# A change to a kernel

A Trainium2 kernel in raw Bass. Each change is traced through the code before it is run; then its result is given, and at the end why.

## The inputs

From the reference program:

~~~python
kernel_name = 'mk_decoder_postln_d1_seqx_r4_4fc5f6'
~~~

The reference program's inputs, by name, type and shape:

~~~text
x: float32 [2, 512, 1024]
ctx_4096: float32 [2, 1024, 1024]
L0_attn_wq: float32 [4096, 1024]
L0_attn_wk: float32 [1024, 1024]
L0_attn_wv: float32 [1024, 1024]
L0_attn_wo: float32 [1024, 4096]
L0_xattn_x1_scale: float32 [1]
L0_xattn_x1_zp: float32 [1]
L0_xattn_x2_scale: float32 [1]
L0_xattn_x2_zp: float32 [1]
L0_ffn_w_gate: float32 [2752, 1024]
L0_ffn_w_up: float32 [2752, 1024]
L0_ffn_w_down: float32 [1024, 2752]
~~~

## The kernel

This version passes the check below. Parts that the changes do not touch are left out, as marked.

~~~python
from contextlib import ExitStack
import concourse.bass as bass
from concourse import mybir
F32 = mybir.dt.float32
F32R = mybir.dt.float32r
BF16 = mybir.dt.bfloat16
U32 = mybir.dt.uint32
U8 = mybir.dt.uint8
I32 = mybir.dt.int32
ALU = mybir.AluOpType
ACT = mybir.ActivationFunctionType
AX_X = mybir.AxisListType.X
P = 128
BATCH, SEQ, DM = 2, 512, 1024
TOK = BATCH * SEQ
TILES = TOK // P
TPB = SEQ // P
DC = DM // P
HQ, HKV, HD = 32, 8, 128
GROUP = HQ // HKV
UNITS = GROUP * BATCH
KCTX = 1024
KC = KCTX // P
FFN = 2752
FC = -(-FFN // P)
REST = FFN - (FC - 1) * P
SAMPLE = 256
HALF = 512
NH = DM // HALF
SCALE = float(HD) ** -0.5
EPS = 1e-5
MASKED = -3.0e38
ROUND = 12582912.0
QMAX = 255.0
LOW_BY_POOL = 6
CENTRE = 128.0
PA11, PS2, PA12, PS3, PS1, PA22, PS4 = range(7)
PRODUCTS = (PA11, PS2, PA12, PS3, PS1, PA22, PS4)
FIRST_ORDER = (PA11, PS1, PA12, PS2, PS3, PA22, PS4)
# ... lines 40 to 50 stand in the diff
def wait(engine, semaphore, count):
    if not isinstance(count, int) or count > 0:
        engine.wait_ge(semaphore, count)
def build(nc, x_rows, x_cols, w_att, ctx_rows, x1_scale, x1_zp, x2_scale, x2_zp, w_gu, w_down, out):
    with ExitStack() as stack:
        def sem(name):
            return stack.enter_context(nc.semaphore(name))
        at = [(nc.sbuf_base + 63) // 64 * 64]
        def place(name, shape, dtype, offset=None):
            size = 4 if dtype in (F32, F32R, U32) else 2 if dtype == BF16 else 1
            for n in shape[1:]:
                size *= n
            if offset is None:
                offset = at[0]
                at[0] += (size + 63) // 64 * 64
            return nc.alloc_sbuf_tensor_at(name, shape, dtype, offset=offset)
        at_ident = at[0]
        ident = place("ident", [P, P], F32)
        ident_bf = place("ident_bf", [P, P], BF16)
        later = place("later", [P, P], F32)
        masked = place("masked", [P, P], F32)
        upto = place("upto", [P, P], F32)
        ones_bf = place("ones_bf", [P, P], BF16)
        prm = place("prm", [P, 24], F32)
        row_max = place("row_max", [P, 2, TPB], F32)
        exp_bias = place("exp_bias", [P, 2, TPB], F32)
        row_sum = place("row_sum", [P, 2, TPB], F32)
        row_inv = place("row_inv", [P, 2, TPB], F32)
        ln = place("ln", [P, 4, 24], F32)
        shift = place("shift", [P, 2, 1], F32)
        misfits = place("misfits", [P, 3], F32)
        misfit = place("misfit", [P, 1], BF16)
        general = place("general", [P, 1], I32)
        at_resid = at[0]
        xo_h, xo_l = [None] * 7, [None] * 7
        xo_at = [0] * 7
        for i in (PS1, PA22, PS3, PS2, PA12, PS4, PA11):
            xo_at[i] = at[0]
            xo_h[i] = place(f"xo_h{i}", [P, KH, SEQ], F32R)
            xo_l[i] = place(f"xo_l{i}", [P, KH, SEQ], F32R)
        at_k = at[0]
        k_h = [place("k_h0", [P, SEQ], F32R), None]
        k_l = [place("k_l0", [P, SEQ], F32R), None]
        v_h = [place("v_h0", [P, TPB, HD], F32R), None]
        v_l = [place("v_l0", [P, TPB, HD], F32R), None]
# ... lines 96 to 219 left out
        wp_kept = [sem("wp_kept0"), sem("wp_kept1")]
# ... lines 221 to 265 left out
        sizes_ready = sem("sizes_ready")
# ... lines 267 to 270 left out
        fu_checked = sem("fu_checked")
        fu_added = sem("fu_added")
        fu_kept = [sem("fu_kept0"), sem("fu_kept1")]
# ... lines 274 to 276 left out
        u_silu = sem("u_silu")
        u_product = sem("u_product")
        u_step = sem("u_step")
        u_sized = sem("u_sized")
        u_signed = sem("u_signed")
        u_stored = sem("u_stored")
# ... lines 283 to 321 left out
        def contexts(g, j, first, last):
            if not first and not last and j in (1, 3):
# ... lines 324 to 364 left out
        def x_arrived(engine, block, c):
            if block == X11:
                engine.wait_ge(x_part[block][c], 16)
            elif block == X12:
# ... lines 369 to 403 left out
        def is_down(s):
            return s >= EARLY_GU if s < EARLY else (s - EARLY) % UNITS >= 6
        def size_of(s):
            return 2 if is_down(s) else s % 2
        def tile_of(g, s, gu, dn, gu_lead=0, lead=0):
            if s < EARLY:
                return dn[FC - EARLY_D + s - EARLY_GU + lead] if is_down(s) else gu[FC - 1 + gu_lead, s]
            j = s - EARLY
# ... lines 412 to 414 left out
        def place_of(s):
            return s % 2 + (2 if s >= EARLY else 0)
        def unit_at(s):
            return f_down[place_of(s)] if is_down(s) else f_unit[place_of(s)]
        def early_tile(n, k):
            if n < UNITS_FROM or n >= UNITS_FROM + len(EARLY_STEPS) or k not in EARLY_STEPS[n - UNITS_FROM]:
                return None
            before = EARLY_STEPS[:n - UNITS_FROM]
            return sum(len(steps) for steps in before) + EARLY_STEPS[n - UNITS_FROM].index(k)
# ... lines 424 to 428 left out
        PAIRS = FC // 2
# ... lines 430 to 442 left out
        def _(sp):
# ... lines 444 to 458 left out
            def keep(n, i):
                if i == PS3:
                    sp.wait_ge(c1_done, copy_count(n, C_11))
                    sp.dma_start(quad_rows(n, 0, 0), c_1[:, :]).then_inc(c11_kept, 16)
                if i == PS1:
                    sp.wait_ge(sums_done, corner_count(n, C_22))
                    sp.dma_start(quad_rows(n, 1, 1), c_22[:, :]).then_inc(c22_kept, 16)
                if i == PA22:
                    sp.wait_ge(sums_done, corner_count(n, C_21))
                    sp.dma_start(quad_rows(n, 1, 0), c_3[:, :]).then_inc(c21_kept, 16)
                if i == PS4:
                    sp.wait_ge(sums_done, corner_count(n, C_12))
                    sp.dma_start(quad_rows(n, 0, 1), c_2[:, :]).then_inc(c12_kept, 16)
# ... lines 472 to 496 left out
            def keep_head(g, h, e, count):
                sp.wait_ge(wp_low, count)
                sp.dma_start(wo_high[g + 1, h], plain(wp_h[e][:, :])).then_inc(wp_kept[e], 16)
                sp.dma_start(wo_low[g + 1, h], plain(wp_l[e][:, :])).then_inc(wp_kept[e], 16)
            def load_tile(g, s):
                sp.dma_start(f_raw[place_of(s)][:, :], tile_of(g, s, w_gu, w_down)).then_inc(fr_loaded[s % 2], 16)
            def keep_tile(g, s):
                n = s if g is None else g * UNITS + (s - UNITS)
                sp.wait_ge(fu_checked, n + 1)
                unit = f_down[place_of(s)][:, :] if is_down(s) else plain(f_unit[place_of(s)][:, :])
                if g is None and not is_down(s):
                    joined = u_gu[FC - 1 + 10, 0].rearrange("p (c r) -> p c r", r=P)
                    sp.dma_start(joined[:, :, s * REST:(s + 1) * REST],
                                 unit.rearrange("p (c r) -> p c r", r=P)[:, :, 0:REST]).then_inc(fu_kept[s % 2], 16)
                    return
                sp.dma_start(tile_of(g, s, u_gu, u_dn, 10, 3), unit).then_inc(fu_kept[s % 2], 16)
            def tiles_slot(g, j, first, last):
                if first:
                    if j == UNITS - 1:
                        sp.wait_ge(prod_done, last_product(PS3))
                        load_tile(1, EARLY)
                    return
                if j > 0:
                    keep_tile(g, EARLY + j - 1)
                elif not (isinstance(g, int) and g == 1):
                    keep_tile(g - 1, EARLY + UNITS - 1)
                if j + 1 < UNITS:
                    load_tile(g, EARLY + j + 1)
                elif not last:
                    load_tile(g + 1, EARLY)
# ... lines 527 to 530 left out
            def slot(g, j, first, last):
                if not (last and j + 2 >= UNITS):
                    load_query(g, j + 2)
                if first and j < 6:
                    for event in SLOT_PRODUCTS[j]:
                        keep(*late_product(event))
# ... lines 537 to 544 left out
                if first and j in (4, 5):
# ... lines 546 to 548 left out
                if first and j == 7:
                    for i, source in ((S1, x1_scale), (Z1, x1_zp), (S2, x2_scale), (Z2, x2_zp)):
                        sp.dma_start(param(i), source.rearrange("(a b) -> a b", a=1).to_broadcast([P, 1])).then_inc(prm_loaded, 16)
                if not first and j in (0, 2):
                    if last:
                        for odd in range(2):
                            load_context(2 * (HKV - 2) + j + odd, odd)
                    else:
                        load_context(g * 2 + (j // 2 - 2), j // 2)
                tiles_slot(g, j, first, last)
            sp.dma_start(a_block(0, 0, 0), w_att[0, 0][:, 0:HALF]).then_inc(first_raw[0], 16)
            for block in (X11, X12, X21, X22):
                half, b = (block == X21 or block == X22), (block == X12 or block == X22)
                for c in range(KH):
                    part = {X11: c, X12: c // 2}.get(block, 0)
                    sp.dma_start(x_raw(block, c), x_cols[half * KH + c, :, b * SEQ:(b + 1) * SEQ]).then_inc(x_part[block][part], 16)
                if block == X11:
                    sp.dma_start(raw[0][:, 1, :], w_att[1, 0]).then_inc(first_raw[1], 16)
                if block == X12:
                    sp.dma_start(a_block(0, 0, 1), w_att[0, 0][:, HALF:DM]).then_inc(first_raw[2], 16)
            load_quad(1)
            load_quad(2)
            sp.wait_ge(c1_done, 1)
            sp.dma_start(quad_rows(0, 0, 0), c_1[:, :]).then_inc(c11_kept, 16)
            sp.wait_ge(c1_done, 2)
            sp.dma_start(quad_rows(0, 1, 0), c_3[:, :]).then_inc(c21_kept, 16)
            sp.wait_ge(c1_done, 3)
            sp.dma_start(quad_rows(0, 0, 1), c_2[:, :]).then_inc(c12_kept, 16)
            sp.wait_ge(c1_done, 4)
            sp.dma_start(quad_rows(0, 1, 1), c_22[:, :]).then_inc(c22_kept, 16)
            for n in range(1, QUADS - 2):
                if n == QUADS - 4:
                    wait_kept(12)
                    for e in range(2):
                        sp.wait_ge(wp_kept[e], 32 * HQ // 2)
                    load_key(0, 0)
                    load_query(0, 0)
                    load_value(0, 0)
                load_quad(n + 2)
                if n == QUADS - 3:
                    load_query(0, 1)
                head = 2 * (n - HEADS_FROM)
                if n == 1:
                    for e in range(2):
                        load_head(0, e, e, None)
                    for i, source in enumerate((w_gu[0, 0], w_gu[0, 1], w_down[0])):
                        sp.dma_start(sample[:, i, :], source[0:1, 0:SAMPLE].to_broadcast([P, SAMPLE])).then_inc(sample_loaded, 16)
                if n == UNITS_FROM:
                    for s in range(2):
# ... lines 598 to 608 stand in the diff
                        if head + 2 < HQ:
                            load_head((head + 2) // GROUP, (head + 2) % GROUP + e, e, None)
            keep_tile(None, EARLY - 1)
            for j in range(UNITS):
                slot(0, j, True, False)
            wait_kept(QUADS)
            for j in range(UNITS):
                slot(1, j, False, False)
            with sp.Fori(2, HKV - 1) as g:
                for j in range(UNITS):
                    slot(g, j, False, False)
            for j in range(UNITS):
                slot(HKV - 1, j, False, True)
            def load_units(c, k, before):
                if before is not None:
                    sp.wait_ge(u_done, before)
                for i in range(2):
                    sp.dma_start(plain(w_h[:, 2 * k + i, :]), u_gu[c + 10, i]).then_inc(u_loaded[k], 16)
            def load_down(c):
                sp.dma_start(d_unit[:, c, :], u_dn[c + 3]).then_inc(ud_loaded, 16)
            keep_tile(HKV - 1, EARLY + UNITS - 1)
            sp.wait_ge(wo_done, OUT_BLOCKS)
            for e in range(2):
                sp.wait_ge(fu_kept[e], 16 * U_TILES // 2)
            path = choose(sp)
            with sp.If(path == 0):
                for k in range(2):
                    load_units(k, k, None)
                sp.wait_ge(cross_done, TILES)
                sp.wait_ge(x1_columns, TILES)
                load_units(2, 0, 3)
                load_units(3, 1, 4)
                with sp.Fori(1, PAIRS - 2) as pair:
                    for k in range(2):
                        load_units(pair * 2 + (2 + k), k, pair * 4 + (2 + 2 * k))
                        load_down(pair * 2 + (k - 2))
                load_units(FC - 2, 0, (PAIRS - 2) * 4 + 2)
                load_down(FC - 6)
                sp.wait_ge(u_done, (PAIRS - 2) * 4 + 4)
                sp.dma_start(plain(w_h[:, 2, :]), u_gu[FC - 1 + 10, 0]).then_inc(u_loaded[1], 16)
                for c in range(FC - 5, FC - 1):
                    load_down(c)
                sp.dma_start(d_unit[P - REST:P, FC - 1, :], u_dn[FC - 1 + 3][0:REST, :]).then_inc(ud_loaded, 16)
                sp.dma_start(d_unit[0:P - REST, FC - 1, :], u_dn[FC - 1 + 3][REST:P, :]).then_inc(ud_loaded, 16)
# ... lines 653 to 679 left out
        def _(pe):
# ... lines 681 to 805 left out
            def slot_of(g, j, first, last):
                early = first and j < 6
                scores(g, j)
                if early:
                    for event in SLOT_PRODUCTS[j]:
# ... lines 811 to 813 left out
                if not first or j >= 2:
                    values(g, j - 2)
                if not first or j >= 1:
# ... lines 817 to 887 left out
            with pe.Fori(1, HQ // 4 + 1) as r:
# ... lines 889 to 891 left out
            for n in range(HQ // 2 + HEADS_FROM, QUADS - 2):
# ... lines 893 to 917 left out
            def joined_products(m):
                i, b = unit_of(m, True)
                pe.wait_ge(u_loaded[1], (PAIRS - 1) * 32 + 16)
                pe.wait_ge(u_product, (PAIRS - 1) * 4 + m - 3)
# ... lines 922 to 945 left out
            def unit_down(t, k, first):
                pe.wait_ge(lhs_ready, t + 1)
                if first:
                    pe.wait_ge(u_product, 2 * FC)
                for half in range(NH):
                    if not first:
# ... lines 952 to 988 left out
            with pe.If(path == 0):
# ... lines 990 to 1003 left out
                with pe.Fori(1, PAIRS - 1) as pair:
                    for m in range(4):
                        unit_products(pair, m, False)
                for m in range(4):
                    if m % 2 == 0:
                        unit_products(PAIRS - 1, m, True)
# ... lines 1010 to 1020 left out
            with pe.Else():
# ... lines 1022 to 1030 left out
                with pe.Fori(1, PAIRS) as pair:
# ... lines 1032 to 1043 left out
        def _(act):
# ... lines 1045 to 1089 left out
            def value_high(g, b):
                act.wait_ge(vt_done, g * BATCH + (b + 1))
                wait(act, pv_done, g * UNITS + (b - 1) * GROUP)
                act.activation(v_h[b][:, :, :], qt(turn_ps), ACT.Copy).then_inc(v_high, 1)
            def copy_current(g, j):
                n = g * UNITS + j
                act.wait_ge(scores_done, n + 1)
                wait(act, pt_done, n - 1)
                act.activation(prob[:, j % 2, 1:TPB, :], score_ps[:, 1:TPB, P:2 * P], ACT.Copy).then_inc(cur_copied, 1)
            def exponentials(g, j):
                par = j % 2
                act.wait_ge(bias_ready, g * UNITS + (j + 1))
                for a in range(TPB):
                    last = act.activation(prob[:, par, a, :], prob[:, par, a, :], ACT.Exp,
                                          bias=exp_bias[:, par, a:a + 1], scale=SCALE,
                                          accum_out=row_sum[:, par, a:a + 1])
                last.then_inc(exp_done, 1)
            def probs_high(g, j):
                n = g * UNITS + j
                act.wait_ge(pt_done, n + 1)
                wait(act, p_masked, n)
                act.activation(pt_h[:, :, :], qt(turn_ps), ACT.Copy).then_inc(p_high, 1)
            def sums_high(g, j):
                n = g * UNITS + j
                par, b, h = unit(j)
                act.wait_ge(pv_done, n + 1)
                if h == 0:
                    if isinstance(g, int) and g == 0:
                        act.wait_ge(prod_done, last_product((PA11, PS4)[b]))
                    else:
                        act.wait_ge(wo_done, g * 16 + (j // GROUP - 1) * 8)
                act.activation(o_h[b][:, h, :], o_ps, ACT.Copy).then_inc(o_high, 1)
            def head_high(n, e):
                act.wait_ge(wp_loaded[e], n * 16 + (16 - HEADS_FROM * 16))
                if isinstance(n, int):
                    if n == HEADS_FROM:
                        act.wait_ge(prod_done, 8)
                    else:
                        act.wait_ge(wp_kept[e], (n - HEADS_FROM) * 32)
                else:
                    act.wait_ge(wp_kept[e], n * 32 - HEADS_FROM * 32)
                act.activation(wp_h[e][:, :], wp_raw[e][:, :], ACT.Copy).then_inc(wp_high, 1)
            def make_tile(g, s):
                e = s % 2
# ... lines 1134 to 1139 stand in the diff
                act.activation(ctx_raw[:, odd, :], ctx_raw[:, odd, :], ACT.Relu,
                               bias=param(Z2), scale=param(R2)).then_inc(ctx_scaled, 1)
            def quantise_context(k, odd):
                act.wait_ge(ctx_rounded, k + 1)
                act.activation(ctx_q[:, k if isinstance(k, int) else bass.ds(k, 1), :], ctx_raw[:, odd, :], ACT.Identity,
                               bias=param(UNROUND)).then_inc(ctx_quant, 1)
            def slot_of(g, j, first, last):
                events = SLOT_PRODUCTS[j] if first and j < 6 else ()
                def late(event):
                    n, i = late_product(event)
                    behind(n, i, n + 1, (n + 1) // 2, (n + 1) % 2, n + 1 < QUADS)
                copy_current(g, j)
                if not (last and j == UNITS - 1):
                    query_high(g, j + 1)
                for k, odd, loads in contexts(g, j - 1, first, last):
                    quantise_context(k, odd)
                for event in events[:1]:
                    late(event)
                exponentials(g, j)
                for event in events[1:]:
# ... lines 1160 to 1165 stand in the diff
                    if first and j == 2:
                        act.wait_ge(w_low, block_count(QUADS - 2, PS4))
                    key_high(g, j // GROUP + 1)
                if j % GROUP == 0:
                    value_high(g, j // GROUP)
                for k, odd, loads in contexts(g, j, first, last):
                    act.wait_ge(prm_ready, 1)
                    scale_context(k, odd, loads)
                if not first:
                    make_tile(g, EARLY + j)
            plain_block(PA11, 0, 0, 0)
            for c in range(KH):
                x_split(X11, c)
            plain_block(PS1, 1, 0, 1)
            for c in range(KH):
                x_split(X12, c)
            plain_block(PA12, 0, 1, 2)
            plain_block(PA22, 1, 1, 1)
            for block in (X21, X22):
                for c in range(KH):
                    x_split(block, c)
            for c in range(KH):
                x_sum_split(PS1, c)
            block_high(1, 0, 1, PA11)
            plain_copy(0, 0, c_1)
            block_high(1, 0, 1, PS1)
            plain_copy(1, 7, c_3)
            plain_copy(2, 1, c_2)
            block_high(1, 0, 1, PA12)
            block_high(1, 0, 1, PS2)
            plain_copy(3, 6, c_22)
            for c in range(KH):
                x_sum_split(PS2, c)
            first_sum(1)
            block_high(1, 0, 1, PS3)
            for c in range(KH):
                x_sum_split(PS3, c)
            block_high(1, 0, 1, PA22)
            for c in range(KH):
                x_sum_split(PA22, c)
            block_high(1, 0, 1, PS4)
            block_high(2, 1, 0, PA11)
            for i in PRODUCTS[1:]:
                behind(1, i, 2, 1, 0, True)
            with act.Fori(1, HQ // 4 + 1) as r:
                for odd in range(2):
                    for i in PRODUCTS:
# ... lines 1213 to 1221 stand in the diff
                    if early_tile(n, k) is not None:
                        make_tile(None, early_tile(n, k))
            for n in range(QUADS - 4, QUADS - 2):
                for k, i in enumerate(PRODUCTS):
                    behind(n, i, n + 1, (n + 1) // 2, (n + 1) % 2, True)
                    if early_tile(n, k) is not None:
                        make_tile(None, early_tile(n, k))
# ... lines 1229 to 1237 stand in the diff
                for j in range(UNITS):
                    slot_of(g, j, False, False)
            for j in range(UNITS):
                slot_of(HKV - 1, j, False, True)
            def root(k, t):
                act.wait_ge(ln_var[k], t + 1)
                act.activation(ln_of(k, t)[:, 15:16], ln_of(k, t)[:, 14:15], ACT.Sqrt).then_inc(ln_root[k], 1)
            def normed(k, t):
                act.wait_ge(ln_scale[k], t + 1)
                act.activation(resid[:, t, :], resid[:, t, :], ACT.Identity, bias=ln_of(k, t)[:, 20:21],
                               scale=ln_of(k, t)[:, 19:20]).then_inc(ln_done[k], 1)
            def scale_rows(t):
                act.wait_ge(ln_done[0], t + 1)
                if t == 0:
                    act.wait_ge(misfit_row, 1)
                    for e in range(2):
                        act.wait_ge(fu_kept[e], 16 * U_TILES // 2)
                wait(act, x_quant, t - 1)
                act.activation(x_scaled[:, t % 2, :], resid[:, t, :], ACT.Relu,
                               bias=param(Z1), scale=param(R1)).then_inc(x_scaled_done, 1)
            def copy_turned(t):
                act.wait_ge(xq_turned, t + 1)
                wait(act, cross_done, t - 1)
                act.activation(x_qt[:, t % 2], bank(4).bitcast(BF16).rearrange("p (c q) -> p c q", c=DC),
                               ACT.Copy).then_inc(xq_ready, 1)
            def row_shift(t):
                act.wait_ge(rows_summed, t + 1)
                wait(act, x1_moved, t - 1)
                act.activation(shift[:, t % 2, :], bank(5)[:, 0:1], ACT.Copy, scale=param(NZ2S)).then_inc(shift_ready, 1)
            def columns_high(t):
                act.wait_ge(x2_turned, t + 1)
                if t == 0:
                    act.wait_ge(ctx_quant, BATCH * KC)
                act.activation(xt_h[:, :, t * P:(t + 1) * P], ps[:, 2:4, :].rearrange("p a (c q) -> p (a c) q", q=P),
                               ACT.Copy)
            def columns_whole(t):
                wait(act, x2_low, t)
                act.activation(x2_whole[:, :, :], ps[:, 2:4, :].rearrange("p a (c q) -> p (a c) q", q=P),
                               ACT.Copy).then_inc(x2_copied, 1)
            def slot(i):
                if 4 <= i < TILES + 4:
                    root(1, i - 4)
                if 1 <= i < TILES + 1:
                    normed(0, i - 1)
                if 5 <= i < TILES + 5:
                    columns_high(i - 5)
                if 3 <= i < TILES + 3:
                    row_shift(i - 3)
                if 1 <= i < TILES + 1:
                    scale_rows(i - 1)
                if 2 <= i < TILES + 2:
                    copy_turned(i - 2)
                if 5 <= i < TILES + 5:
                    columns_whole(i - 5)
                if i < TILES:
                    root(0, i)
                if 4 <= i < TILES + 4:
                    normed(1, i - 4)
            g = HKV - 1
            sums_high(g, 6)
            probs_high(g, 7)
            slot(0)
            sums_high(g, 7)
            for i in range(1, TILES + 5):
                slot(i)
            def unit_silu(pair, m, joined):
                n = pair * 4 + m
                act.wait_ge(u_done, n + 1)
                wait(act, u_product, n - 1)
                if isinstance(n, int) and n == 0:
                    act.wait_ge(x_quant, TILES)
                    act.wait_ge(xq_turned, TILES)
                if joined:
                    act.activation(u_act[P - REST:P, 1, :], bank(U_BANK[m])[0:REST, :], ACT.Silu,
                                   scale=param(SIZE_G128)[0:REST, :]).then_inc(u_silu, 1)
                    return
                act.activation(u_act[:, m % 2, :], bank(U_BANK[m]), ACT.Silu, scale=param(SIZE_G128)).then_inc(u_silu, 1)
            def unit_size(pair, m):
                act.wait_ge(u_product, pair * 4 + (m + 1))
                act.activation(u_size[:, m % 2, :], u_val[:, m % 2, :], ACT.Abs).then_inc(u_sized, 1)
            def unit_store(pair, m, by_batch):
                i, b = unit_of(m, by_batch)
# ... lines 1320 to 1341 stand in the diff
                               scale=-1.0).then_inc(lhs_ready, 1)
            def unit_out(t, half):
                n = t * NH + half
                act.wait_ge(y_done, n + 1)
                wait(act, y_added2, n - 1)
                values = bank(U_BANK[t % 2] + half)
                act.activation(y_size[:, half, :], values, ACT.Abs, scale=param(SIZE_D128))
                act.activation(y_sign[:, half, :], values, ACT.Sign).then_inc(y_read, 1)
            def gate_act(pair, m):
                n = pair * 4 + m
                act.wait_ge(gu_done, n + 1)
                wait(act, v_done, n - 1)
                act.activation(silu[:, m % 2, :], bank(2 * m), ACT.Silu, scale=1.0 / 128.0).then_inc(silu_done, 1)
                act.wait_ge(bounded, n + 1)
                i, b = m % 2, m // 2
                act.activation(inter[:, pair * 2 + i, b * SEQ:(b + 1) * SEQ], act_i[:, m % 2, :], ACT.Relu,
                               bias=param(TOP), scale=-1.0).then_inc(inter_done, 1)
            def gate_act_pair(pair, last):
                for m in range(4):
                    gate_act(pair, m)
                    if m >= 2 and not last:
                        for i in range(2):
                            act.wait_ge(f_loaded[i], pair * 32 + (32 + 16 * (m - 2) + 16))
                            act.activation(w_h[:, 2 * (m - 2) + i, :], w_raw[:, i, :], ACT.Copy).then_inc(f_high, 1)
            def down_high(part, c, i, slot, fresh):
                n = c + part * FC
                act.wait_ge(d_loaded[i], (c - i) * 8 + (part * FC * 8 + 16))
                if fresh and part == 0:
                    act.wait_ge(gu_done, 2 * FC - 1 + c // 2)
                elif fresh and c == 3:
                    act.wait_ge(down_done, TPB)
                elif fresh:
                    act.wait_ge(d_used, FC - 3 + c)
                else:
                    act.wait_ge(d_used, c + (part * (FC - 1) - 3))
                act.activation(w_h[:, slot, :], w_raw[:, i, :], ACT.Copy).then_inc(d_high, 1)
                if part == 0 and fresh:
                    act.wait_ge(inter_done, 2 * FC)
                act.activation(xt_h[:, slot, 0:SEQ], inter[:, c, part * SEQ:(part + 1) * SEQ], ACT.Identity,
                               bias=param(TOP128), scale=-128.0).then_inc(inter_ready, 1)
            def copy_left(part, t):
                act.wait_ge(down_done, part * TPB + t + 1)
                if part == 1 and t == 0:
                    act.wait_ge(g_done, TPB)
                act.activation(dn_v[:, t, 0:HALF], bank(t * NH), ACT.Copy).then_inc(dn_left, 1)
            def general_root(n):
                act.wait_ge(g_var, n + 1)
# ... lines 1389 to 1400 stand in the diff
                        root(2, t - 1)
                    unit_out(t, 1)
                    if t + 2 < TILES:
                        stage(t + 2)
                    if t > 0:
                        normed(2, t - 1)
                root(2, TILES - 1)
            with act.Else():
                act.wait_ge(wo_done, OUT_BLOCKS)
                for c in range(2):
                    for i in range(2):
                        act.wait_ge(f_loaded[i], c * 16 + 16)
                        act.activation(w_h[:, 2 * c + i, :], w_raw[:, i, :], ACT.Copy).then_inc(f_high, 1)
                gate_act_pair(0, False)
                with act.Fori(1, FC // 2 - 1) as pair:
                    gate_act_pair(pair, False)
                gate_act_pair(FC // 2 - 1, True)
                for part in range(2):
                    off = part * (FC % 4)
                    for c in range(4):
                        if part == 1 and c == 3:
                            for t in range(TPB):
                                copy_left(0, t)
                        down_high(part, c, c % 2, (c + off) % 4, True)
                    with act.Fori(0, DN_TURNS) as r:
                        for k in range(4):
                            down_high(part, r * 4 + (4 + k), k % 2, (k + off) % 4, False)
                        if part == 1:
                            general_root(r)
                    for c in range(FC - 2, FC):
                        down_high(part, c, c % 2, (c + off) % 4, False)
                for t in range(TPB):
                    copy_left(1, t)
                for t in range(TPB):
                    general_root(TPB + t)
        @block.gpsimd
        def _(pool):
            pool.memset(ident[:, :], 0.0).then_inc(consts, 1)
            pool.memset(later[:, :], 1.0).then_inc(consts, 1)
            pool.memset(ones_bf[:, :], 1.0).then_inc(consts, 1)
            pool.memset(masked[:, :], 0.0).then_inc(consts, 1)
            pool.memset(upto[:, :], 1.0).then_inc(consts, 1)
            pool.wait_ge(consts, 5)
            pool.affine_select(out=ident[:, :], in_=ident[:, :], compare_op=ALU.not_equal, fill=1.0, base=0,
# ... lines 1445 to 1489 left out
            def slot_of(g, j, first, last):
                events = SLOT_PRODUCTS[j] if first and j < 6 else ()
# ... lines 1492 to 1497 left out
                if not first or j >= 1:
# ... lines 1499 to 1509 left out
            with pool.Fori(1, HQ // 4 + 1) as r:
# ... lines 1511 to 1515 left out
            for n in range(HQ // 2 + HEADS_FROM, QUADS - 4):
# ... lines 1517 to 1571 left out
            with pool.If(path != 0):
                pool.wait_ge(cross_done, TILES)
                with pool.Fori(0, PAIRS) as pair:
# ... lines 1575 to 1586 left out
        def _(dve):
# ... lines 1588 to 1698 left out
            def find_sizes():
# ... lines 1700 to 1708 left out
                dve.tensor_scalar(param(SIZE_D128), param(SIZE_D), 128.0, None, ALU.mult).then_inc(sizes_ready, 1)
            def add_misfits(n, s):
                dve.wait_ge(fu_checked, n + 1)
                wait(dve, fu_added, n)
                dve.tensor_tensor(misfits[:, 0:1], misfits[:, 0:1], misfits[:, 1 + s % 2:2 + s % 2], ALU.add).then_inc(fu_added, 1)
            def check_tile(g, s):
# ... lines 1715 to 1720 left out
                dve.scalar_tensor_tensor(out=raw, in0=unit, scalar=param(SIZE_G + size_of(s)), in1=raw, op0=ALU.mult,
                                         op1=ALU.not_equal, accum_out=misfits[:, 1 + s % 2:2 + s % 2]).then_inc(fu_checked, 1)
# ... lines 1723 to 1726 left out
            def slot_of(g, j, first, last):
                events = SLOT_PRODUCTS[j] if first and j < 6 else ()
# ... lines 1729 to 1736 left out
                if not first and j > 0:
                    check_tile(g, EARLY + j - 1)
# ... lines 1739 to 1741 left out
                if not first or j >= 2:
                    sums_low(g, j - 2)
                if not first or j >= 1:
# ... lines 1745 to 1749 left out
                if not first and j == UNITS - 1:
                    check_tile(g, EARLY + j)
                for k, odd, loads in contexts(g, j, first, last):
# ... lines 1753 to 1778 left out
            with dve.Fori(1, HQ // 4 + 1) as r:
# ... lines 1780 to 1789 left out
            check_tile(None, EARLY - 1)
# ... lines 1791 to 1885 left out
                        add_half(i + 2, half)
                    if half == 0:
                        ln_link(0, i - 1, 4)
                ln_link(1, i - 4, 0)
                if i < TILES:
                    dve.wait_ge(y_added, TILE_ADDED[i])
                ln_half(0, i, 0)
                ln_link(1, i - 4, 1)
                ln_half(0, i, 1)
                ln_link(1, i - 4, 2)
                ln_variance(0, i)
                ln_link(1, i - 4, 3)
                ln_link(1, i - 4, 4)
                if 1 <= i < TILES + 1:
                    round_rows(i - 1)
                if LOW_BY_POOL + 5 <= i < TILES + 5:
                    columns_low(i - 5)
            dve.wait_ge(fu_checked, U_TILES)
            dve.wait_ge(fu_added, U_TILES - 1)
            dve.tensor_reduce(misfit[:, :], misfits[:, :], AX_X, ALU.max).then_inc(misfit_row, 1)
            g = HKV - 1
            for half in range(NH):
                add_half(2, half)
            sums_low(g, 6)
            probs_low(g, 7)
            context_sums(0)
            slot(0)
            for half in range(NH):
                add_half(3, half)
            sums_low(g, 7)
            for i in range(1, 4):
                slot(i)
            for i in range(4, TILES + 5):
                slot(i)
            def size(dst, value):
                return dve.scalar_tensor_tensor(out=dst, in0=value, scalar=-1.0, in1=value, op0=ALU.mult, op1=ALU.max)
            def rounded_up(dst, rounded, sizes):
                return dve.scalar_tensor_tensor(out=dst, in0=rounded, scalar=ROUND, in1=sizes, op0=ALU.subtract, op1=ALU.is_gt)
            def integer_part(dst, rounded, up):
                return dve.scalar_tensor_tensor(out=dst, in0=rounded, scalar=ROUND, in1=up, op0=ALU.subtract, op1=ALU.subtract)
            def with_sign(dst, sizes, signed):
                return dve.scalar_tensor_tensor(out=dst.bitcast(U32), in0=signed.bitcast(U32), scalar=0x80000000,
                                                in1=sizes.bitcast(U32), op0=ALU.bitwise_and, op1=ALU.bitwise_or)
            def unit_product(pair, m, joined):
# ... lines 1930 to 1935 stand in the diff
                    return
                dve.scalar_tensor_tensor(out=u_val[:, m % 2, :], in0=bank(U_BANK[m] + 1), scalar=param(SIZE_U),
                                         in1=u_act[:, m % 2, :], op0=ALU.mult, op1=ALU.mult).then_inc(u_product, 1)
            def unit_truncate(pair, m):
                n = pair * 4 + m
                sizes = u_size[:, m % 2, :]
                def then(k, instruction):
                    instruction.then_inc(u_step, 1)
                    dve.wait_ge(u_step, n * U_STEPS + k)
                dve.wait_ge(u_sized, n + 1)
                then(1, dve.tensor_scalar(u_round[:, :], sizes, 128.0, ROUND, ALU.min, ALU.add))
                then(2, rounded_up(sizes, u_round[:, :], sizes))
                then(3, integer_part(sizes, u_round[:, :], sizes))
                with_sign(sizes, sizes, u_val[:, m % 2, :]).then_inc(u_signed, 1)
            def unit_pair(pair, first, last):
                for m in range(4):
                    unit_product(pair, m, last and m % 2 == 1)
                    if m > 0 and not (last and m == 2):
                        unit_truncate(pair, m - 1)
                    if m == 0 and not first:
                        unit_truncate(pair - 1, 3)
                    if last and m == 1:
                        unit_truncate(pair, 1)
            Y_STEPS = 4
            def unit_finish(t, half):
                n = t * NH + half
                cols = slice(half * HALF, (half + 1) * HALF)
                sizes, rounded, whole = y_size[:, half, :], y_round[:, half, :], y_int[:, half, :]
                def then(k, instruction):
                    instruction.then_inc(y_step, 1)
                    if half == 0:
                        ln_link(2, t - 1, k - 1)
                    dve.wait_ge(y_step, n * Y_STEPS + k)
                dve.wait_ge(y_read, n + 1)
                then(1, dve.tensor_scalar(rounded, sizes, 128.0, ROUND, ALU.min, ALU.add))
                then(2, rounded_up(whole, rounded, sizes))
                then(3, integer_part(whole, rounded, whole))
                then(4, dve.tensor_tensor(whole, whole, y_sign[:, half, :], ALU.mult))
                dve.scalar_tensor_tensor(out=resid[:, t, cols], in0=whole, scalar=127.0, in1=resid[:, t, cols],
                                         op0=ALU.min, op1=ALU.add).then_inc(y_added2, 1)
                if half == 0:
                    ln_link(2, t - 1, Y_STEPS)
                dve.wait_ge(y_added2, n + 1)
                ln_half(2, t, half)
# ... lines 1980 to 2030 left out
            with dve.If(path == 0):
                unit_pair(0, True, False)
                with dve.Fori(1, PAIRS - 1) as pair:
                    unit_pair(pair, False, False)
                unit_pair(PAIRS - 1, False, True)
                unit_truncate(PAIRS - 1, 3)
# ... lines 2037 to 2094 left out
~~~

## The check

Each version is built for the chip and then run in the instruction-level simulator with its race detector on. The run must end, and the outputs must be finite and agree with the reference within bounds. A version can fail by a data race, a semaphore race, a deadlock, NaN or inf, wrong values, a read of memory that it has not written, or a refusal by the build. The simulator fills memory that was never written with NaN and refuses most reads of bytes that still belong to an earlier tile.

## Change 1, to the kernel above

~~~diff
--- before.py
+++ after.py
@@ -40,11 +40,11 @@
 OPENS = (PA11, PS2, PS1, PA22)
 QUADS = (HQ + 2 * HKV) // 2
 KH = DC // 2
-SLOT_PRODUCTS = ((0, 1, 2), (3, 4, 5), (6, 7, 8), (9, 10, 11), (12,), (13,))
+SLOT_PRODUCTS = ((0, 1, 2), (3, 4), (5, 6, 7), (8, 9), (10, 11), (12, 13))
 PLAIN_BLOCKS = (PA11, PS1, PA12, PA22)
 HEADS_FROM = 2
 UNITS_FROM = HQ // 2 + HEADS_FROM
-EARLY_STEPS = (0, 3, 6), (2, 5), (1, 4), (0, 3, 6)
+EARLY_STEPS = (2, 5), (1, 4), (0, 3, 6), (2, 4, 6)
 EARLY_GU, EARLY_D = 2, 8
 EARLY = EARLY_GU + EARLY_D
 U_TILES = 3 * FC
@@ -598,11 +598,11 @@
                         load_tile(None, s)
                 for k, i in enumerate(PRODUCTS):
                     s = early_tile(n, k)
+                    keep(n, i)
                     if s is not None and s >= 1:
                         keep_tile(None, s - 1)
                         if s + 1 < EARLY:
                             load_tile(None, s + 1)
-                    keep(n, i)
                     if 0 <= head < HQ and i in (PS3, PS4):
                         e = int(i == PS4)
                         keep_head(head // GROUP, head % GROUP + e, e, head + e + 1)
@@ -1134,6 +1134,9 @@
                 n = s // 2 if g is None else g * (UNITS // 2) + (s // 2 - UNITS // 2)
                 act.wait_ge(fr_loaded[e], n * 16 + 16)
                 wait(act, fu_kept[e], n * 16)
+                if s == 0:
+                    act.wait_ge(sizes_ready, 1)
+                    act.wait_ge(wp_kept[1], 16 * HQ)
                 act.activation(unit_at(s)[:, :], f_raw[place_of(s)][:, :], ACT.Copy, scale=param(INV_G + size_of(s))).then_inc(fu_made, 1)
             def scale_context(k, odd, loads):
                 act.wait_ge(ctx_loaded[odd], loads * 16)
@@ -1160,6 +1163,9 @@
                     late(event)
                 if not first or j >= 2:
                     sums_high(g, j - 2)
+                if first and j == 1:
+                    act.wait_ge(fu_checked, EARLY)
+                    act.wait_ge(fu_kept[1], 16 * EARLY // 2)
                 if not first or j >= 1:
                     probs_high(g, j - 1)
                 if j % GROUP == 2 and not (last and j > GROUP):
@@ -1213,9 +1219,6 @@
                         behind(r * 2 + odd, i, r * 2 + (odd + 1), r + odd, 1 - odd, True)
                         if i in (PS2, PA22):
                             head_high(r * 2 + odd, int(i == PA22))
-            act.wait_ge(sizes_ready, 1)
-            for e in range(2):
-                act.wait_ge(wp_kept[e], 16 * HQ)
             for n in range(UNITS_FROM, QUADS - 4):
                 for k, i in enumerate(PRODUCTS):
                     behind(n, i, n + 1, (n + 1) // 2, (n + 1) % 2, True)
@@ -1229,9 +1232,7 @@
                 if n == QUADS - 4:
                     key_high(0, 0)
                     query_high(0, 0)
-            act.wait_ge(fu_checked, EARLY)
-            for e in range(2):
-                act.wait_ge(fu_kept[e], 16 * EARLY // 2)
+            act.wait_ge(fu_kept[0], 16 * EARLY // 2)
             for j in range(UNITS):
                 slot_of(0, j, True, False)
             with act.Fori(1, HKV - 1) as g:
@@ -1320,22 +1321,38 @@
                 act.wait_ge(u_signed, pair * 4 + (m + 1))
                 act.activation(inter[:, pair * 2 + i, b * SEQ:(b + 1) * SEQ], u_size[:, m % 2, :], ACT.Relu,
                                bias=param(TOP), scale=-1.0).then_inc(u_stored, 1)
-            def unit_pair(pair, first, last):
+            def unit_pair(pair, first):
                 for m in range(4):
-                    unit_silu(pair, m, last and m % 2 == 1)
+                    unit_silu(pair, m, False)
                     unit_size(pair, m)
-                    if m > 0 and not (last and m == 2):
-                        unit_store(pair, m - 1, first or last)
-                    if m == 0 and not first:
+                    if m > 0:
+                        unit_store(pair, m - 1, first)
+                    elif not first:
                         unit_store(pair - 1, 3, False)
-                    if last and m == 1:
-                        unit_store(pair, 1, True)
-                        stage(0)
+            def last_pair():
+                pair = PAIRS - 1
+                unit_silu(pair, 0, False)
+                unit_size(pair, 0)
+                unit_silu(pair, 1, True)
+                unit_store(pair - 1, 3, False)
+                act.wait_ge(u_stored, pair * 4)
+                unit_size(pair, 1)
+                unit_store(pair, 0, True)
+                unit_store(pair, 1, True)
+                stage(0)
+                unit_silu(pair, 2, False)
+                unit_size(pair, 2)
+                unit_silu(pair, 3, True)
+                unit_size(pair, 3)
+                stage(1)
+                unit_store(pair, 2, True)
+                unit_store(pair, 3, True)
             def stage(t):
                 if t == 0:
                     act.wait_ge(u_stored, 2 * FC - 2)
                 if t == 1:
                     act.wait_ge(u_done, 2 * FC)
+                if t == TPB:
                     act.wait_ge(u_stored, 2 * FC)
                 wait(act, y_done, (t - 1) * NH)
                 act.activation(lhs[t % 2][:, :, :], inter[:, :, t * P:(t + 1) * P], ACT.Identity, bias=param(TOP),
@@ -1389,12 +1406,10 @@
                 act.activation(ln[:, 0, 15:16], ln[:, 0, 14:15], ACT.Sqrt).then_inc(g_root, 1)
             path = choose(act)
             with act.If(path == 0):
-                unit_pair(0, True, False)
+                unit_pair(0, True)
                 with act.Fori(1, PAIRS - 1) as pair:
-                    unit_pair(pair, False, False)
-                unit_pair(PAIRS - 1, False, True)
-                unit_store(PAIRS - 1, 3, True)
-                stage(1)
+                    unit_pair(pair, False)
+                last_pair()
                 for t in range(TILES):
                     unit_out(t, 0)
                     if t > 0:
@@ -1930,6 +1945,7 @@
                 n = pair * 4 + m
                 dve.wait_ge(u_silu, n + 1)
                 if joined:
+                    dve.wait_ge(u_signed, n - 1)
                     dve.scalar_tensor_tensor(out=u_val[P - REST:P, 1, :], in0=bank(U_BANK[m])[REST:P, :],
                                              scalar=param(SIZE_U)[REST:P, :], in1=u_act[P - REST:P, 1, :],
                                              op0=ALU.mult, op1=ALU.mult).then_inc(u_product, 1)
~~~

### Trace

1. Hunks in order.
 - `SLOT_PRODUCTS`: the fourteen late products of quads 22 and 23 are regrouped over slots 0 to 5. `EARLY_STEPS`: new steps for the ten early tiles.
 - SP: `keep(n, i)` moves ahead of `keep_tile` and `load_tile`.
 - `make_tile`: at `s == 0` it waits for `sizes_ready` and `wp_kept[1]`.
 - ACT `slot_of`, first slot 1: waits for `fu_checked` and `fu_kept[1]`. The earlier block of waits is removed, and `wp_kept[0]` is not waited for there any more.
 - Before slot 0, only `fu_kept[0]` remains.
 - `unit_pair` and the new `last_pair`: order on `u_act`, `u_size`, `inter`, `lhs`. `stage(1)` no longer waits for `u_stored` at `2 * FC`; `stage(TPB)` does.
 - DVE joined `unit_product`: a wait on `u_signed`.

2. Counts. `QUADS` = 24, `UNITS_FROM` = 18, so n = 18..21. The new steps hold 2+2+3+3 = 10 tiles, equal to `EARLY`. `SLOT_PRODUCTS` still holds events 0 to 13 once each in order. `early_tile` gives s=0 at (18,2), s=1 at (18,5), s=2 at (19,1), s=9 at (21,6). All closed by arithmetic.

3. SP order. Can `keep` ahead of `load_tile` form a cycle? Tiles 0 and 1 are loaded at the head of n=18. At (18,5) SP now waits in `keep(18, PA22)` for a corner sum, then `keep_tile(None, 0)`, then `load_tile(None, 2)`. ACT needs tile 2 at (19,1), after its work for (18,5). Product (18, PA22) takes blocks made during quad 17's steps, so it does not need tile 2. At (21,6), `keep(21, PS4)` precedes `keep_tile(None, 8)`; tile 9 was loaded at the step of tile 8, (21,4). No printed line closes a cycle. Does `keep_head` collide? At n=18 `head` is 32, outside `0 <= head < HQ`.

4. `wp_kept[1]` reaches 16 heads × 32 = 512 = `16 * HQ`, all issued by n=17, so the wait can be met and needs every increment. What of `wp_kept[0]`? ACT no longer waits at (18,2) for the `wp_kept[0]` count of head 30's copies out of `wp_h[0]` and `wp_l[0]`. That matters only if `f_unit[0]` lies over `wp_h[0]` or `wp_l[0]`, and the placement is left out. Tile s=0 also waits for `fr_loaded[0]`. SP itself waits for both semaphores at n=20. The question stays open without a printed fault. `sizes_ready` is taken at s=0, before any `param(INV_G ...)` read, and later tiles follow it on ACT.

5. Tile counts at the attention start. Each parity has five tiles × 16 = 80 = `16 * EARLY // 2`. `fu_kept[0]` is complete when `keep_tile(None, 8)` lands; SP issues it at (21,6). `fu_kept[1]` needs `keep_tile(None, EARLY - 1)`, which SP issues ahead of its slots after `fu_checked` 10; DVE runs `check_tile(None, EARLY - 1)` ahead of its later work. ACT reaches the moved wait in slot 1, having made tile 9 at (21,6). Neither can depend on ACT slot 1. Group 1's keeps come after `make_tile` in later slots, so no other increment can meet the wait early.

6. What may ACT write before the moved waits? Slots 0 and 1 write `prob`, query buffers and `v_h[0]`; the first `probs_high`, writing `pt_h`, comes right after the waits. Whether parity-1 tile buffers share bytes with the earlier writes is in left-out placement lines. `v_h0` itself is placed in the printed run after `at_k` as its own name. No printed overlap.

7. Regrouped events against `sums_high`. At slot 2, unit 0 needs `last_product(PA11)`, event 7, now last of slot 2; PE runs a slot's events ahead of `values(g, j - 2)`. At slot 6, unit 4 needs `last_product(PS4)`, event 13, in slot 5. SP at slot 7 needs PS3, event 10, in slot 4. Blocks for quad 23 are made by events 0 to 6 in slots 0 to 2, and event 7 needs the block from event 0. ACT's `key_high` at j=2 waits for `w_low`, not for event 8, which moved to slot 3. No cycle; lines 537 to 548 of SP are not printed.

8. Last pair, counts. `FC` = 22, `PAIRS` = 11, so n = 40..43. ACT: silu 40, size 40, silu 41, store 39, `u_stored >= 40`, size 41, store 40, store 41, stage 0, silu 42, size 42, silu 43, size 43, stage 1, store 42, store 43. DVE: product 40, truncate 39, product 41, truncate 40, truncate 41, product 42, product 43, truncate 42, truncate 43.
 - Store 39 needs `u_signed` 40, from truncate 39, which needs `u_sized` 40 from the pair before.
 - Product 41 needs `u_silu` 42 (issued before store 39) and `u_signed` 40.
 - Size 41 needs `u_product` 42. Stage 0 needs `u_stored` 42 from stores 40 and 41.
 - Product 43 needs `u_silu` 44 and `u_signed` 42, from truncate 41, already issued. ACT's size 42 needs only product 42, and silu 43 only `u_product` 42 and `u_done` 44.
 Everything can be met.

9. Buffers there. Product 41 overwrites `u_val[64:, 1]`: truncate 39 read it, closed by `dve.wait_ge(u_signed, n - 1)`; ACT's size 39 read it, closed by `u_sized` 40. Product 43: size 41 closed by `u_sized` 42, truncate 41 by `u_signed` 42. Size 41 overwrites `u_size[:, 1]` read by store 39: closed by `act.wait_ge(u_stored, pair * 4)`. Silu 41 overwrites `u_act[64:, 1]` read by product 39: closed by `u_product` ≥ 40. Size 43 waits for nothing new, but store 41 is complete through stage 0's 42.

10. Does stage 1 read unfinished `inter`? It reads columns 128 to 255, batch 0. With `by_batch`, stores 40 and 41 give batch 0 of chunks 20 and 21 and are covered by 42; stores 42 and 43 write columns 512 and up. Stages 2 and 3 are also batch 0, and stage 4 waits for 44 because `TPB` = 4. The earlier chunks precede. `lhs[1]` keeps `u_done` 2·FC = 44; a sharing of `lhs[1]` with `u_size` or `u_val` is not shown.

11. PE use of banks after stage 1: `unit_down` waits `u_product` 2·FC when `first`, and PE issue is in order, so tile 1's banks have been read by every product. Closes.

12. Forecast. Counts, waits and the reordered tail agree. The riskiest new access is stage 1's early read of `inter`, closed by stage 0's `u_stored` wait of 42 and the batch split. The dropped `wp_kept[0]` wait is the main residual risk. The version is expected to pass.

Verdict before the run: it passes the check (chance of passing: 67 in 100).

### Result

The version passed the check. It also gave the right result on a Trainium2 chip.

## Why change 1 passed

A near version failed with a data race:

~~~text
RaceCondition: Single-core race (core 0)
WRITE(u_val_179) without proper synchronization with prior op READ(u_val_179) which is DVE instruction #1442, but this WRITE is only synchronized with DVE instructions through #1441.
[cut]
~~~

From that version to this one:

~~~diff
--- before.py
+++ after.py
@@ -1336,4 +1336,5 @@
                 unit_silu(pair, 1, True)
                 unit_store(pair - 1, 3, False)
+                act.wait_ge(u_stored, pair * 4)
                 unit_size(pair, 1)
                 unit_store(pair, 0, True)
@@ -1945,4 +1946,5 @@
                 dve.wait_ge(u_silu, n + 1)
                 if joined:
+                    dve.wait_ge(u_signed, n - 1)
                     dve.scalar_tensor_tensor(out=u_val[P - REST:P, 1, :], in0=bank(U_BANK[m])[REST:P, :],
                                              scalar=param(SIZE_U)[REST:P, :], in1=u_act[P - REST:P, 1, :],
~~~

The tail of the path-0 loop could most easily have broken. `last_pair` issues `unit_silu(pair, 1, True)` before `unit_store(pair - 1, 3, False)`, so DVE's joined `unit_product` for n = 41 can be released by `u_silu` 42 while slot 1 of `u_val` is still in use. On DVE the product for 41 directly follows `unit_truncate(pair - 1, 3)`, whose last instruction, `with_sign`, reads `u_val[:, 1, :]`. The joined product overwrites `u_val[P - REST:P, 1, :]`.

`dve.wait_ge(u_signed, n - 1)` waits for 40, the increment of that `with_sign`; for n = 43 it waits for 42. The near version lacks it, and its message names a write of `u_val` against a read by DVE instruction #1442, synchronised only through #1441. The message does not name the two source lines; likely they are this product and `with_sign`.

The other missing line, `act.wait_ge(u_stored, pair * 4)`, orders ACT's `unit_size` write of `u_size[:, 1, :]` behind the store that reads it. The message does not concern that buffer, and that line alone was not run.

The deciding rule comes from the message: the checker wants a conflicting pair synchronised, by a completion wait or an explicit drain, even between neighbours on DVE. The Vector page measures a same-engine read-after-write hazard, not this write-after-read.

The trace in hindsight. Step 9 decided it: it names truncate 39's read of `u_val` and closes it with the `u_signed` wait for 40, and names the `u_stored` wait for `u_size`. Recounted: n = 40 to 43, `u_signed` 40 and 42, `u_stored` 40, 42 and 44 all agree.

Step 4 is too narrow in "That matters only if `f_unit[0]` lies over `wp_h[0]` or `wp_l[0]`": the removed wait also stood ahead of ACT's write of `f_unit[1]` at (18, 5). SP's `wp_kept` waits at `QUADS - 4` cover its own later loads.

Step 6's list of what ACT writes before the moved waits is incomplete: `exponentials` also writes `row_sum` through `accum_out`, and the `late` events of slots 0 and 1 run there too.

Steps 4, 6 and 10 rested on left-out placement; step 7 on unprinted SP lines. The pass settles those doubts for the simulator, and the chip gave the right result.

To carry over. When a double-buffered tail is reordered so that a product is released earlier, check for every overwritten slot that a completion wait or an explicit drain covers the last read, including a read by the preceding instruction on the same engine.
